# A change to a kernel

A Trainium2 kernel in raw Bass. Each change is traced through the code before it is run; then its result is given, and at the end why.

## The inputs

From the reference program:

~~~python
kernel_name = 'mk_seq_preln_d1_jaxref_r8_f1b352'
~~~

The reference program's inputs, by name, type and shape:

~~~text
L0_attn_x: float32 [8, 512, 128]
L0_attn_g: float32 [1]
L0_attn_uv_w: float32 [640, 128]
L0_attn_gamma: float32 [2, 128]
L0_attn_beta: float32 [2, 128]
L0_attn_w_rel: float32 [255]
L0_attn_o_w: float32 [128, 256]
L0_attn_res_scale: float32 [128]
L0_ffn_gamma: float32 [128]
L0_ffn_beta: float32 [128]
L0_ffn_Wr: float32 [128, 8]
L0_ffn_br: float32 [8]
L0_ffn_W1: float32 [8, 128, 512]
L0_ffn_b1: float32 [8, 512]
L0_ffn_W2: float32 [8, 512, 128]
L0_ffn_b2: float32 [8, 128]
~~~

## The kernel

This version passes the check below. Parts that the changes do not touch are left out, as marked.

~~~python
import concourse.bass as bass
from concourse import mybir
from contextlib import ExitStack
BATCH, L, D, S, E = 8, 512, 128, 128, 256
NE, F, TOPK = 8, 512, 2
P = 128
T = L // P
NT = BATCH * T
ROWS = BATCH * L
REGION = ROWS + P
SLOTS = NE * REGION + P
NSLOT = 8
NBLK = -(-(ROWS * TOPK // P + NE - 1) // NSLOT) * NSLOT
# ... lines 14 to 21 stand in the diff
    f32, u32, i32 = mybir.dt.float32, mybir.dt.uint32, mybir.dt.int32
    ALU = mybir.AluOpType
    ACT = mybir.ActivationFunctionType
    AX = mybir.AxisListType.X
    slots = nc.dram_tensor("slots", [SLOTS, RW], f32).ap()
# ... lines 27 to 30 left out
    with ctx:
        def sb(name, shape, dt=f32):
            return ctx.enter_context(nc.sbuf_tensor(name, shape, dt))
        def sem(name):
            return ctx.enter_context(nc.semaphore(name))
        def ps(name, shape):
            return ctx.enter_context(nc.psum_tensor(name, shape, f32))
        B_xT, B_m = ps("B_xT", [P, 512]), ps("B_m", [P, 512])
        B_uv, B_S, B_o = ps("B_uv", [P, 1024]), ps("B_S", [P, 2, 512]), ps("B_o", [P, 1024])
# ... lines 40 to 42 left out
        B_y = (B_o[:, 0:D], B_o[:, 512:512 + D])
        ident = sb("ident", [P, P])
        flip = sb("flip", [P, P])
        ones = sb("ones", [P, P])
        before = sb("before", [P, P])
# ... lines 48 to 54 stand in the diff
        dest = sb("dest", [P, TOPK, T])
        zrow = sb("zrow", [P, RW])
        uvw_raw = sb("uvw_raw", [P, 5, D])
        ow_raw = sb("ow_raw", [P, E])
# ... lines 59 to 71 stand in the diff
        br_rep = sb("br_rep", [P, NE])
# ... lines 73 to 83 stand in the diff
        st1 = sb("st1", [P, T, 6])
        mv1 = sb("mv1", [P, T, 2])
        c1 = sb("c1", [P, T])
# ... lines 87 to 92 stand in the diff
        xT = sb("xT", [P, L])
        th_u = sb("th_u", [P, 1024])
        th_b = sb("th_b", [P, L])
        th_v = sb("th_v", [P, 1024])
# ... lines 97 to 112 stand in the diff
        x1 = sb("x1", [P, T, D])
        st2 = sb("st2", [P, T, 6])
# ... lines 115 to 122 stand in the diff
        lg = sb("lg", [P, T, NE])
        mx = sb("mx", [P, T])
# ... lines 125 to 140 left out
        cnt = sb("cnt", [P, NE])
        cnt_i = sb("cnt_i", [P, NE], i32)
        nb_i = sb("nb_i", [P, NE], i32)
# ... lines 144 to 150 stand in the diff
        blk_s = sb("blk_s", [P, NBLK])
        blk_r = sb("blk_r", [P, NBLK])
# ... lines 153 to 158 left out
        h, hT = K[:, 0:2, :], K[:, 2:4, :]
        yd = sb("yd", [P, 2, D])
# ... lines 161 to 183 stand in the diff
        scattered = sem("scattered")
        cnt_ps, tab_step, tails = sem("count_ps"), sem("table_step"), sem("tails_zeroed")
        blk_loaded = [sem(f"blk_loaded{n}") for n in range(NSLOT)]
        blk_stored = [sem(f"blk_stored{n}") for n in range(NSLOT)]
        xbT_ps, xbT_ready = sem("xbT_ps"), sem("xbT_ready")
        h_ps, h_ready = sem("h_ps"), sem("h_ready")
        hT_ps, hT_ready = sem("hT_ps"), sem("hT_ready")
        y_ps, yd_ready, y_ready = sem("y_ps"), sem("yd_ready"), sem("y_ready")
# ... lines 192 to 197 left out
        def after(eng, s, value):
            if not isinstance(value, int) or value > 0:
                eng.wait_ge(s, value)
        def tok(b):
            return bass.ds(b * T, T)
# ... lines 203 to 219 left out
                yield n, n
        def slot_count(n, m):
# ... lines 222 to 233 stand in the diff
            sp.dma_start(W1s[:, :].rearrange("p (e f) -> p e f", e=NE),
                         W1.rearrange("e h f -> h e f")).then_inc(s_ld_w, 16)
            sp.dma_start(W2s[:, :].rearrange("p (e c d) -> p e c d", e=NE, c=T),
# ... lines 237 to 247 stand in the diff
            def load_block(n, k):
                row = sp.value_load(row_tab[0:1, bass.ds(n, 1)], min_val=0, max_val=SLOTS - P)
                sp.dma_start(xb[:, k, :], slots[bass.ds(row, P), :]).then_inc(blk_loaded[k], 16)
# ... lines 251 to 268 left out
        def _(pool):
            pool.memset(ones[:, :], 1.0).then_inc(s_pool0, 1)
            pool.memset(ident[:, :], 0.0).then_inc(s_pool0, 1)
            pool.memset(flip[:, :], 0.0).then_inc(s_pool0, 1)
            pool.memset(minus_half[:, :], -0.5).then_inc(s_pool0, 1)
            pool.memset(upto[:, :, :], 1.0).then_inc(s_pool0, 1)
# ... lines 275 to 286 stand in the diff
                               base=1 - P, pattern=[[1, P]], channel_multiplier=1).then_inc(s_pool0, 1)
            pool.affine_select(out=before[:, :], in_=ones[:, :], compare_op=ALU.is_gt, fill=0.0,
                               base=0, pattern=[[1, P]], channel_multiplier=-1).then_inc(s_pool0, 1)
            pool.affine_select(out=upto[:, :, :], in_=upto[:, :, :], compare_op=ALU.is_ge, fill=0.0,
                               base=0, pattern=[[1, NE], [-1, NE]], channel_multiplier=0).then_inc(s_pool0, 1)
            pool.memset(zrow[:, D:D + 1].bitcast(u32), NOWHERE).then_inc(s_pool0, 1)
            pool.wait_ge(s_pool0, POOL0)
            pool.dma_start(slots[NE * REGION:SLOTS, :], zrow[:, :]).then_inc(tails, 16)
            pool.wait_ge(s_ld_rep, 16 * 4)
            def ln1_pow(b):
                pool.wait_ge(ln1_var, b + 1)
                pool.tensor_tensor(rs1[:, :, :], pw1[:, :, :],
                                   minus_half[:, :].rearrange("p (a t) -> p a t", a=2),
                                   ALU.pow).then_inc(ln1_rstd, 1)
            def residual(b):
                pool.wait_ge(z_ready, b + 1)
                pool.tensor_tensor(z[:, :, :], z[:, :, :], res_rep[:, :].unsqueeze(1).broadcast_to([P, T, D]),
                                   ALU.mult).then_inc(res_step, 1)
                pool.wait_ge(res_step, 2 * b + 1)
                after(pool, x1_ready, b)
                pool.tensor_tensor(res[:, :, :], z[:, :, :], x_all[:, tok(b), :], ALU.add).then_inc(res_step, 1)
            def ln2_pow(b):
                pool.wait_ge(ln2_var, b + 1)
# ... lines 310 to 330 stand in the diff
                        c = k * T + t
                        pool.indirect_dma_start(
                            out=slots, out_offset=bass.IndirectOffsetOnAxis(ap=pos[:, c:c + 1], axis=0),
                            in_=rows[:, k, t, :], in_offset=None).then_inc(scattered, 16)
            for p, a, r in pipeline(pool):
# ... lines 336 to 338 left out
                    residual(p)
                if r is not None:
# ... lines 341 to 354 stand in the diff
                pool.indirect_dma_start(
                    out=y2, out_offset=bass.IndirectOffsetOnAxis(ap=xb[:, k, D:D + 1].bitcast(u32), axis=0),
# ... lines 357 to 362 left out
        def _(act):
            act.dma_start(w_row[:, 0:NREL], w_rel).then_inc(s_ld_skew, 16)
# ... lines 365 to 374 stand in the diff
            act.dma_start(w_long, w_row[:, :]).then_inc(s_ld_skew, 16)
            act.wait_ge(s_ld_skew, 32)
            act.dma_start(w_skew[:, :], bass.AP(tensor=w_long.tensor, offset=0,
                                                ap=[[1, P], [1, 7 * P]])).then_inc(s_ld_skew, 16)
            act.dma_start(res_rep[:, :], res_scale.partition_broadcast(P)).then_inc(s_ld_rep, 16)
            act.dma_start(fg_rep[:, :], ffn_gamma.partition_broadcast(P)).then_inc(s_ld_rep, 16)
            act.dma_start(fb_rep[:, :], ffn_beta.partition_broadcast(P)).then_inc(s_ld_rep, 16)
            act.dma_start(br_rep[:, :], br.partition_broadcast(P)).then_inc(s_ld_rep, 16)
            def evac_xT(b):
                act.wait_ge(xT_ps, b + 1)
# ... lines 385 to 391 stand in the diff
            def evac_xnT(b):
                act.wait_ge(xnT_ps, b + 1)
                after(act, logit_ps, b)
                nc.scalar.activation(xnT[:, :], B_m[:, :], ACT.Copy).then_inc(xnT_ready, 1)
# ... lines 396 to 410 stand in the diff
                    after(act, h_ps, n)
                    nc.scalar.activation(xbT[:, (m + 1) % 2, :], B_T[(m + 1) % 2], ACT.Copy).then_inc(xbT_ready, 1)
                if 0 <= m - 1 < NBLK:
                    act.wait_ge(hT_ps, n)
                    after(act, y_ps, n - 2)
                    nc.scalar.activation(hT[:, (m - 1) % 2, :], B_hT[(m - 1) % 2], ACT.Relu).then_inc(hT_ready, 1)
# ... lines 417 to 421 left out
        def _(te):
            te.wait_ge(s_pool0, POOL0)
            te.wait_ge(s_ld_uvw, 32)
            for c in range(4):
                last = nc.tensor.transpose(B_uv[:, c * P:(c + 1) * P], uvw_raw[:, c, :], ident[:, :])
            nc.tensor.transpose(B_uv[:, 4 * P:5 * P], uvw_raw[:, 4, :], ident[:, :])
# ... lines 428 to 455 stand in the diff
                last.then_inc(proj_ps, 1)
            def scores(b):
                te.wait_ge(rope_step, ROPE * (b + 1))
                for j in range(T):
                    after(te, s_evac, 4 * b + j - 1)
                    nc.tensor.matmul(B_S[:, j % 2, :], qk[:, 1, j * P:(j + 1) * P], qk[:, 0, :],
                                     start=True, stop=True).then_inc(s_ps, 1)
            def attend(b):
# ... lines 464 to 470 stand in the diff
                last.then_inc(av_ps, 1)
            def output(b):
                te.wait_ge(gated, b + 1)
                after(te, pos_step, POS * (b - 1) + 1)
                for t in range(T):
                    for c in range(2):
                        last = nc.tensor.matmul(B_m[:, t * P:(t + 1) * P], go[:, c, t * P:(t + 1) * P], owT[:, c, :],
                                                start=(c == 0), stop=(c == 1))
# ... lines 479 to 485 stand in the diff
            def router(b):
                te.wait_ge(xnT_ready, b + 1)
                for t in range(T):
                    last = nc.tensor.matmul(B_m[:, t * NE:(t + 1) * NE], xnT[:, t * P:(t + 1) * P], wr_sb[:, :],
                                            start=True, stop=True)
                last.then_inc(logit_ps, 1)
# ... lines 492 to 499 left out
                                        start=False, stop=True)
                last.then_inc(prefix_ps, 1)
# ... lines 502 to 540 stand in the diff
                    te.wait_ge(blk_loaded[(m + 1) % NSLOT], slot_count(n + 1, m + 1))
                    after(te, xbT_ready, n)
                    nc.tensor.transpose(B_T[(m + 1) % 2], xb[:, (m + 1) % NSLOT, 0:D], ident[:, :]).then_inc(xbT_ps, 1)
                if 0 <= m < NBLK:
                    w = te.value_load(w_tab[0:1, bass.ds(n, 1)], min_val=0, max_val=(NE - 1) * F)
                    te.wait_ge(xbT_ready, n + 1)
# ... lines 547 to 565 left out
        def _(dve):
            def chain(s, total, b):
                count = [0]
                def link(ins, wait=True):
                    count[0] += 1
                    assert count[0] <= total
                    ins.then_inc(s, 1)
                    if wait:
                        dve.wait_ge(s, total * b + count[0])
                return link
            tt, ts, stt = nc.vector.tensor_tensor, nc.vector.tensor_scalar, nc.vector.scalar_tensor_tensor
            cp, red = nc.vector.tensor_copy, nc.vector.tensor_reduce
# ... lines 578 to 600 stand in the diff
                for t in range(T):
                    last = nc.vector.bn_stats(st1[:, t, :], x_all[:, bass.ds(b * T + t, 1), :].rearrange("p a d -> p (a d)"))
                link(last)
                apart(dve)
                for t in range(T):
                    last = nc.vector.bn_aggr(mv1[:, t, :], st1[:, t, :])
                link(last)
                ts(pw1[:, 0, :], mv1[:, :, 1], EPS, None, ALU.add)
                link(ts(c1[:, :], mv1[:, :, 1], EPS * EPS, EPS ** 3, ALU.mult, ALU.add))
# ... lines 610 to 621 stand in the diff
                    last = ts(xs[:, t, :], x_all[:, bass.ds(b * T + t, 1), :].rearrange("p a d -> p (a d)"),
                              mv1[:, t, 0:1], rg[:, t:t + 1], ALU.subtract, ALU.mult)
                last.then_inc(xs_ready, 1)
# ... lines 625 to 655 stand in the diff
                tt(go[:, :, :], B_o[:, :].rearrange("p (c l) -> p c l", c=2),
                   u2[:, :].rearrange("p (c l) -> p c l", c=2), ALU.mult).then_inc(gated, 1)
            def ln2(b):
                link = chain(ln2_step, 2, b)
# ... lines 660 to 670 left out
                    last = nc.vector.bn_aggr(mv2[:, t, :], st2[:, t, :])
                link(last)
# ... lines 673 to 685 stand in the diff
                tne = [P, T, NE]
                link(tt(lg[:, :, :], B_m[:, 0:T * NE].rearrange("p (t e) -> p t e", t=T),
                        br_rep[:, :].unsqueeze(1).broadcast_to(tne), ALU.add))
                link(red(mx[:, :], lg[:, :, :], AX, ALU.max))
                link(tt(lm[:, :, :], lg[:, :, :], mx[:, :].unsqueeze(2).broadcast_to(tne), ALU.subtract), wait=False)
                dve.wait_ge(exp_done, b + 1)
                link(red(sm[:, :], ex[:, :, :], AX, ALU.add))
                link(nc.vector.reciprocal(ri[:, :], sm[:, :]))
                link(tt(pr[:, :, :], ex[:, :, :], ri[:, :].unsqueeze(2).broadcast_to(tne), ALU.mult))
                apart(dve)
                for t in range(T):
                    last = nc.vector.max(p8[:, t, :], pr[:, t, :])
                link(last)
                apart(dve)
                for t in range(T):
                    last = nc.vector.max_index(i8[:, t, :], p8[:, t, :], pr[:, t, :])
                link(last)
            def top(b):
                link = chain(top_step, TOP, b)
# ... lines 705 to 709 left out
            def positions(b):
                link = chain(pos_step, POS, b)
# ... lines 712 to 725 left out
            dve.wait_ge(s_dve0, 1)
# ... lines 727 to 750 stand in the diff
                if r is not None:
# ... lines 752 to 757 stand in the diff
            count = [0]
            def tab(ins):
                count[0] += 1
                ins.then_inc(tab_step, 1)
                dve.wait_ge(tab_step, count[0])
# ... lines 763 to 769 stand in the diff
            tab(tt(cumw[:, :, :], upto[:, :, :], nb[:, :].unsqueeze(1).broadcast_to([P, NE, NE]), ALU.mult))
# ... lines 771 to 777 left out
            tab(stt(blk_r2[:, :], blk_e[:, :], float(REGION), blk_r[:, :], ALU.mult, ALU.add))
# ... lines 779 to 801 stand in the diff
                    dve.wait_ge(h_ps, n + 1)
                    after(dve, hT_ps, n - 1)
                    tt(h[:, m % 2, :], B_h[m % 2], b1_rep[:, bass.ds(w, F)], ALU.add).then_inc(h_ready, 1)
# ... lines 805 to 811 stand in the diff
            dve.wait_ge(acc_ready, BATCH)
            for b in range(BATCH):
                dve.wait_ge(fin_loaded[b % 4], 16 * (b // 4 + 1))
                a = acc[:, b * T:(b + 1) * T, :]
                tt(a, a, fin[:, b % 4, :, 0, :], ALU.add).then_inc(fin_step, 1)
# ... lines 817 to 841 left out
~~~

## The check

Each version is built for the chip and then run in the instruction-level simulator with its race detector on. The run must end, and the outputs must be finite and agree with the reference within bounds. A version can fail by a data race, a semaphore race, a deadlock, NaN or inf, wrong values, a read of memory that it has not written, or a refusal by the build. The simulator fills memory that was never written with NaN and refuses most reads of bytes that still belong to an earlier tile. The race detector takes semaphore waits and drains, with what follows from them, as order. Queue order serves between TensorE's matmuls and transposes, except in the row-tile case below; on another engine it does not order a compute instruction's write after an earlier compute instruction's read, whatever the distance. It also counts as data races, when nothing orders them, two engines on one PSUM bank and 32-partition quadrant, reads included; two matmuls from different row tiles of one tiling mode into one bank and quadrant; and two Pool instructions in which different Q7 cores both read or both write the same 16 partitions, the cores being counted from each operand's start partition. A wait on an engine's compute instruction covers its earlier compute instructions. Most reads of SBUF or PSUM bytes last written under another tensor's name are refused, padding included.

## Change 1, to the kernel above

~~~diff
--- before.py
+++ after.py
@@ -14,8 +14,8 @@
 RW = D + 2
 NOWHERE = ROWS * TOPK + 808
 EPS = 1e-5
-POOL0, ROPE, SOFT, TOP, POS = 17, 4, 8, 3, 8
-TAIL_AT, TAB, C_ROW = 2, 16, 5
+POOL0, ROPE, SOFT, TOP, POS = 16, 3, 8, 3, 8
+TAIL_AT, TAB = 2, 16
 HALF = S // 2
 def build_layer(nc, x, g, uv_w, gamma, beta, w_rel, o_w, res_scale, ffn_gamma, ffn_beta,
                 Wr, br, W1, b1, W2, b2, rope_cos, rope_sin, out):
@@ -48,7 +48,6 @@
         minus_half = sb("minus_half", [P, 2 * T])
         iota8 = sb("iota8", [P, NE])
         region8 = sb("region8", [P, NE])
-        tail8 = sb("tail8", [P, NE])
         upto = sb("upto", [P, NE, NE])
         blk_id = sb("blk_id", [P, NBLK])
         blk128 = sb("blk128", [P, NBLK])
@@ -59,13 +58,11 @@
         uvT = sb("uvT", [P, 5 * P])
         owT = sb("owT", [P, 2, D])
         G = sb("G", [P, 7 * P])
-        gb = sb("gb", [P, 2, 2, 2])
+        gb = sb("gb", [P, 2, 2])
+        g_half = sb("g_half", [P, 2])
         g_col = sb("g_col", [P, 1])
         cosT = sb("cosT", [P, L])
         sinT = sb("sinT", [P, L])
-        RA = sb("RA", [P, 2, L])
-        RB = sb("RB", [P, 2, L])
-        RC = sb("RC", [P, 2, L])
         res_rep = sb("res_rep", [P, D])
         fg_rep = sb("fg_rep", [P, D])
         fb_rep = sb("fb_rep", [P, D])
@@ -73,11 +70,11 @@
         wr_sb = sb("wr_sb", [P, NE])
         W1s = sb("W1s", [P, NE * F])
         W2s = sb("W2s", [P, NE * F])
-        b2_row = sb("b2_row", [1, NE * D])
+        b2_rep = sb("b2_rep", [P, NE, D])
         b1_rows = sb("b1_rows", [NE * T, P])
         b1T = sb("b1T", [P, NE * T])
-        c_sum = sb("c_sum", [1, D])
-        d_rep = sb("d_rep", [P, NE * D])
+        c_sum = sb("c_sum", [P, D])
+        d_rep = sb("d_rep", [P, NE, D])
         x_all = sb("x_all", [P, NT, D])
         b1_rep = x_all[:, :, :].rearrange("p t d -> p (t d)")
         acc = sb("acc", [P, NT, D])
@@ -87,6 +84,7 @@
         pw1 = sb("pw1", [P, 2, T])
         rs1 = sb("rs1", [P, 2, T])
         rg = sb("rg", [P, T])
+        mr1 = sb("mr1", [P, T])
         xs = sb("xs", [P, T, D])
         z = sb("z", [P, T, D])
         res = sb("res", [P, T, D])
@@ -97,16 +95,15 @@
         u2 = sb("u2", [P, 1024])
         v2 = sb("v2", [P, T, E])
         base2 = sb("base2", [P, L])
-        bsw = sb("bsw", [P, L])
+        gbase = sb("gbase", [P, 2, L])
+        gswap = sb("gswap", [P, 2, L])
         t1 = sb("t1", [P, 2, L])
-        tmpR = t1
         w_row = th_u[0:1, 0:2 * L - 1]
         w_skew = th_v[:, 0:7 * P]
         t2 = sb("t2", [P, 2, L])
-        t3 = sb("t3", [P, 2, L])
         qk = sb("qk", [P, 2, L])
-        c_row = t1[0:1, :, :].rearrange("p k l -> p (k l)").rearrange("p (e d) -> p e d", e=NE)
-        d_row = t3[0:1, :, :].rearrange("p k l -> p (k l)").rearrange("p (e d) -> p e d", e=NE)
+        c_rep = gbase[:, :, :].rearrange("p k l -> p (k l)").rearrange("p (e d) -> p e d", e=NE)
+        s_rel = sb("s_rel", [P, 2, L])
         s_sb = sb("s_sb", [P, 2, L])
         K = sb("K", [P, T, L])
         go = sb("go", [P, 2, L])
@@ -115,8 +112,9 @@
         mv2 = sb("mv2", [P, T, 2])
         pw2 = sb("pw2", [P, 2, T])
         rs2 = sb("rs2", [P, 2, T])
+        sc2 = sb("sc2", [P, T])
+        mr2 = sb("mr2", [P, T])
         xs2 = sb("xs2", [P, T, D])
-        y = sb("y", [P, T, D])
         xg2 = sb("xg2", [P, T, D])
         rows = sb("rows", [P, TOPK, T, RW])
         xnT = sb("xnT", [P, L])
@@ -144,7 +142,7 @@
         nb = sb("nb", [P, NE])
         cumw = sb("cumw", [P, NE, NE])
         cum = sb("cum", [P, NE])
-        tail_pos = sb("tail_pos", [P, NE], u32)
+        tail_pos = sb("tail_pos", [P, NE], i32)
         ge = sb("ge", [P, NBLK, NE])
         gen = sb("gen", [P, NBLK, NE])
         blk_e = sb("blk_e", [P, NBLK])
@@ -161,23 +159,23 @@
         yb = u2[:, :].rearrange("p (n d) -> p n d", n=NSLOT)
         fin = W1s[:, :].rearrange("p (n t k d) -> p n t k d", n=4, t=T, k=TOPK)
         s_dve0 = sem("setup_dve_step")
-        s_ld_uvw, s_ld_small, s_ld_skew = sem("uvw_loaded"), sem("small_loaded"), sem("skew_loaded")
+        s_ld_uvw, s_ld_b1, s_ld_small, s_ld_skew = sem("uvw_loaded"), sem("b1_loaded"), sem("small_loaded"), sem("skew_loaded")
         s_w_row, s_ld_rope, s_ld_rep, s_ld_w = sem("bias_row_filled"), sem("rope_loaded"), sem("rep_loaded"), sem("experts_loaded")
         s_pool0 = sem("pool_constants")
         s_wT_ps, s_wT = sem("weights_transposed_psum"), sem("weights_transposed")
-        s_rt = sem("rope_tables_step")
-        s_c_ps, s_c = sem("c_psum"), sem("c_step")
+        s_gh = sem("g_half_ready")
+        s_b1_ps, s_b1, s_c_ps, s_c = sem("b1T_ps"), sem("b1T_ready"), sem("c_ps"), sem("c_step")
         x_loaded = sem("x_loaded")
         ln1_step, ln1_var, ln1_rstd = sem("ln1_step"), sem("ln1_var"), sem("ln1_rstd")
-        rg_ready, xs_ready, z_ready, res_step = sem("rg_ready"), sem("xs_ready"), sem("z_ready"), sem("res_step")
+        mr1_ready, rg_ready, xs_ready, z_ready, res_step = sem("mr1_ready"), sem("rg_ready"), sem("xs_ready"), sem("z_ready"), sem("res_step")
         xT_ps, xT_ready = sem("xT_ps"), sem("xT_ready")
         proj_ps, tanh_done, silu_done = sem("proj_ps"), sem("tanh_done"), sem("silu_done")
-        bsw_ready, rope_step = sem("bsw_ready"), sem("rope_step")
-        s_ps, s_evac, k_ready = sem("scores_ps"), sem("scores_biased"), sem("k_ready")
+        scaled, rope_step = sem("base_scaled"), sem("rope_step")
+        s_ps, s_evac, k_step = sem("scores_ps"), sem("scores_biased"), sem("k_step")
         av_ps, gated, ow_ps, x1_ready = sem("av_ps"), sem("gated"), sem("ow_ps"), sem("x1_ready")
         ln2_step, ln2_var, ln2_rstd = sem("ln2_step"), sem("ln2_var"), sem("ln2_rstd")
-        ln2_done = sem("ln2_done")
-        xn_step, acc_ready = sem("xn_step"), sem("acc_ready")
+        sc2_ready, xs2_ready, acc_ready = sem("sc2_ready"), sem("xs2_ready"), sem("acc_ready")
+        xn_step, xn_copied = sem("xn_step"), sem("xn_copied")
         xnT_ps, xnT_ready, logit_ps = sem("xnT_ps"), sem("xnT_ready"), sem("logit_ps")
         soft_step, exp_done = sem("softmax_step"), sem("exp_done")
         top_step, prefix_ps, pos_step = sem("top_step"), sem("prefix_ps"), sem("pos_step")
@@ -222,12 +220,13 @@
             return 16 * (m // NSLOT + 1) + 16 // NSLOT * (n - m)
         @block.sync
         def _(sp):
-            sp.dma_start(uvw_raw[:, :, :], uv_w.rearrange("(c p) d -> p c d", p=P)).then_inc(s_ld_uvw, 16)
             def load_x(b):
                 sp.dma_start(x_all[:, b * T:(b + 1) * T, :],
                              x[b, :, :].rearrange("(t p) d -> p t d", p=P)).then_inc(x_loaded, 16)
                 sp.wait_ge(x_loaded, 16 * (b + 1))
             load_x(0)
+            sp.dma_start(uvw_raw[:, :, :], uv_w.rearrange("(c p) d -> p c d", p=P)).then_inc(s_ld_uvw, 16)
+            sp.dma_start(b1_rows[:, :], b1.rearrange("e (c p) -> (e c) p", p=P)).then_inc(s_ld_b1, 16)
             sp.dma_start(cosT[:, :], rope_cos).then_inc(s_ld_rope, 16)
             sp.dma_start(sinT[:, :], rope_sin).then_inc(s_ld_rope, 16)
             load_x(1)
@@ -237,11 +236,15 @@
                          W2.rearrange("e (c p) d -> p e c d", p=P)).then_inc(s_ld_w, 16)
             for b in range(2, BATCH):
                 load_x(b)
-            sp.dma_start(b1_rows[:, :], b1.rearrange("e (c p) -> (e c) p", p=P)).then_inc(s_ld_w, 16)
-            sp.dma_start(b2_row[:, :], b2.rearrange("e d -> (e d)").unsqueeze(0)).then_inc(s_ld_w, 16)
+            sp.dma_start(b2_rep[:, :, :].rearrange("p e d -> p (e d)"),
+                         b2.rearrange("e d -> (e d)").partition_broadcast(P)).then_inc(s_ld_w, 16)
             sp.wait_ge(res_step, 2 * BATCH)
             sp.wait_ge(xs_ready, BATCH)
-            sp.dma_start(b1_rep, b1.rearrange("e f -> (e f)").partition_broadcast(P)).then_inc(s_ld_w, 16)
+            sp.dma_start(b1_rep, b1.rearrange("e f -> (e f)").partition_broadcast(P)).then_inc(s_ld_b1, 16)
+            sp.wait_ge(tab_step, TAIL_AT)
+            for e in range(NE):
+                row = sp.value_load(tail_pos[0:1, e:e + 1], min_val=0, max_val=SLOTS - 2 * P)
+                sp.dma_start(slots[bass.ds(row, P), :], zrow[:, :]).then_inc(tails, 16)
             sp.wait_ge(scattered, 16 * TOPK * T * BATCH)
             sp.wait_ge(tails, 16 * (NE + 1))
             sp.wait_ge(tab_step, TAB)
@@ -275,12 +278,11 @@
             pool.memset(zrow[:, :], 0.0).then_inc(s_pool0, 1)
             pool.iota(iota8[:, :], [[1, NE]], 0, 0, allow_small_or_imprecise_dtypes=True).then_inc(s_pool0, 1)
             pool.iota(region8[:, :], [[REGION, NE]], 0, 0, allow_small_or_imprecise_dtypes=True).then_inc(s_pool0, 1)
-            pool.iota(tail8[:, :], [[REGION, NE]], 0, 1, allow_small_or_imprecise_dtypes=True).then_inc(s_pool0, 1)
             pool.iota(blk_id[:, :], [[1, NBLK]], 0, 0, allow_small_or_imprecise_dtypes=True).then_inc(s_pool0, 1)
             pool.iota(blk128[:, :], [[P, NBLK]], 0, 0, allow_small_or_imprecise_dtypes=True).then_inc(s_pool0, 1)
             pool.iota(dest[:, :, :], [[1, TOPK], [TOPK * P, T]], 0, TOPK,
                       allow_small_or_imprecise_dtypes=True).then_inc(s_pool0, 1)
-            pool.wait_ge(s_pool0, 12)
+            pool.wait_ge(s_pool0, 11)
             pool.affine_select(out=ident[:, :], in_=ident[:, :], compare_op=ALU.not_equal, fill=1.0,
                                base=0, pattern=[[-1, P]], channel_multiplier=1).then_inc(s_pool0, 1)
             pool.affine_select(out=flip[:, :], in_=flip[:, :], compare_op=ALU.not_equal, fill=1.0,
@@ -310,21 +312,17 @@
                 pool.tensor_tensor(rs2[:, :, :], pw2[:, :, :],
                                    minus_half[:, :].rearrange("p (a t) -> p a t", a=2),
                                    ALU.pow).then_inc(ln2_rstd, 1)
-            def rows_and_acc(b):
-                pool.wait_ge(ln2_done, 2 * b + 1)
+            def rows_of(b):
+                pool.wait_ge(xs2_ready, b + 1)
                 pool.tensor_tensor(xg2[:, :, :], xs2[:, :, :], fg_rep[:, :].unsqueeze(1).broadcast_to([P, T, D]),
                                    ALU.mult).then_inc(xn_step, 1)
-                pool.wait_ge(xn_step, 3 * b + 1)
+                pool.wait_ge(xn_step, 2 * b + 1)
                 after(pool, scattered, 16 * TOPK * T * b)
-                for k in range(TOPK):
-                    pool.tensor_tensor(rows[:, k, :, 0:D], xg2[:, :, :],
-                                       fb_rep[:, :].unsqueeze(1).broadcast_to([P, T, D]),
-                                       ALU.add).then_inc(xn_step, 1)
-                pool.wait_ge(ln2_done, 2 * b + 2)
-                pool.tensor_tensor(acc[:, tok(b), :], x1[:, :, :], y[:, :, :], ALU.add).then_inc(acc_ready, 1)
+                pool.tensor_tensor(rows[:, 0, :, 0:D], xg2[:, :, :],
+                                   fb_rep[:, :].unsqueeze(1).broadcast_to([P, T, D]), ALU.add).then_inc(xn_step, 1)
             def scatter(b):
                 pool.wait_ge(pos_step, POS * (b + 1))
-                pool.wait_ge(xn_step, 3 * (b + 1))
+                pool.wait_ge(xn_copied, b + 1)
                 apart(pool)
                 for k in range(TOPK):
                     for t in range(T):
@@ -341,14 +339,9 @@
                     scatter(r)
                 if a is not None:
                     ln2_pow(a)
-                    rows_and_acc(a)
+                    rows_of(a)
                 if p is not None and a is not None:
                     residual(p)
-            pool.wait_ge(tab_step, TAIL_AT)
-            for e in range(NE):
-                pool.indirect_dma_start(
-                    out=slots, out_offset=bass.IndirectOffsetOnAxis(ap=tail_pos[:, e:e + 1], axis=0),
-                    in_=zrow[:, :], in_offset=None).then_inc(tails, 16)
             def put(n, k):
                 pool.wait_ge(y_ready, n + 1)
                 apart(pool)
@@ -365,10 +358,7 @@
             act.dma_start(ow_raw[:, :], o_w).then_inc(s_ld_uvw, 16)
             with nc.allow_non_contiguous_dma(reason="512 words, once"):
                 for n, w in enumerate((gamma, beta)):
-                    wt = w.rearrange("k s -> s k")
-                    act.dma_start(gb[:, n, 0, :], wt).then_inc(s_ld_small, 16)
-                    act.dma_start(gb[0:HALF, n, 1, :], wt[HALF:S, :]).then_inc(s_ld_small, 16)
-                    act.dma_start(gb[HALF:S, n, 1, :], wt[0:HALF, :]).then_inc(s_ld_small, 16)
+                    act.dma_start(gb[:, n, :], w.rearrange("k s -> s k")).then_inc(s_ld_small, 16)
                 act.dma_start(g_col[:, :], g.partition_broadcast(P)).then_inc(s_ld_small, 16)
                 act.dma_start(wr_sb[:, :], Wr).then_inc(s_ld_small, 16)
             act.wait_ge(s_w_row, 1)
@@ -385,7 +375,7 @@
                 after(act, proj_ps, 3 * b)
                 nc.scalar.activation(xT[:, :], B_xT[:, :], ACT.Copy).then_inc(xT_ready, 1)
             def tanhs(b):
-                for n, (th, ps) in enumerate(((th_u, B_uv), (th_b, B_xT), (th_v, B_uv))):
+                for n, (th, ps) in enumerate(((th_b, B_xT), (th_u, B_uv), (th_v, B_uv))):
                     act.wait_ge(proj_ps, 3 * b + n + 1)
                     after(act, silu_done, 3 * b + n - 2)
                     nc.scalar.activation(th[:, :], ps[:, :], ACT.Tanh, scale=0.5).then_inc(tanh_done, 1)
@@ -396,15 +386,58 @@
             def exps(b):
                 act.wait_ge(soft_step, SOFT * b + 3)
                 nc.scalar.activation(ex[:, :, :], lm[:, :, :], ACT.Exp).then_inc(exp_done, 1)
+            def tile_affine(outs, ins, scale, bias):
+                for t in range(T):
+                    last = nc.scalar.activation(outs(t), ins(t), ACT.Identity, bias=bias[:, t:t + 1],
+                                                scale=scale[:, t:t + 1])
+                return last
+            def first_norm(b):
+                act.wait_ge(mr1_ready, b + 1)
+                after(act, res_step, 2 * b - 1)
+                tile_affine(lambda t: z[:, t, :], lambda t: x_all[:, bass.ds(b * T + t, 1), :].rearrange("p a d -> p (a d)"),
+                            rs1[:, 0, :], mr1).then_inc(z_ready, 1)
+            def squares(b, j):
+                act.wait_ge(s_evac, 4 * b + j + 1)
+                after(act, k_step, 8 * b + 2 * j - 2)
+                nc.scalar.activation(s_rel[:, j % 2, :], s_sb[:, j % 2, :], ACT.Relu).then_inc(k_step, 1)
+                if j == 0:
+                    after(act, av_ps, b)
+                act.wait_ge(k_step, 8 * b + 2 * j + 1)
+                nc.scalar.activation(K[:, j, :], s_rel[:, j % 2, :], ACT.Square).then_inc(k_step, 1)
+            def scale_base(b):
+                act.wait_ge(s_gh, 1)
+                act.wait_ge(silu_done, 3 * b + 1)
+                after(act, rope_step, ROPE * b - 1)
+                for k in range(2):
+                    nc.scalar.activation(gbase[:, k, :], base2[:, :], ACT.Identity, bias=gb[:, 1, k:k + 1],
+                                         scale=g_half[:, k:k + 1]).then_inc(scaled, 1)
+                for k in range(2):
+                    for lo, hi in ((0, HALF), (HALF, 0)):
+                        nc.scalar.activation(gswap[lo:lo + HALF, k, :], base2[hi:hi + HALF, :], ACT.Identity,
+                                             bias=gb[hi:hi + HALF, 1, k:k + 1],
+                                             scale=g_half[hi:hi + HALF, k:k + 1]).then_inc(scaled, 1)
+            def residual_of_ffn(b):
+                act.wait_ge(sc2_ready, b + 1)
+                tile_affine(lambda t: acc[:, bass.ds(b * T + t, 1), :].rearrange("p a d -> p (a d)"),
+                            lambda t: x1[:, t, :], sc2, mr2).then_inc(acc_ready, 1)
+            def copy_rows(b):
+                act.wait_ge(xn_step, 2 * b + 2)
+                nc.scalar.activation(rows[:, 1, :, 0:D], rows[:, 0, :, 0:D], ACT.Copy).then_inc(xn_copied, 1)
             for p, a, r in pipeline(act):
+                if a is not None:
+                    for j in range(T):
+                        squares(a, j)
                 if r is not None:
                     evac_xnT(r)
-                if p is not None:
-                    evac_xT(p)
-                if r is not None:
                     exps(r)
                 if p is not None:
+                    first_norm(p)
+                    evac_xT(p)
                     tanhs(p)
+                    scale_base(p)
+                if a is not None:
+                    residual_of_ffn(a)
+                    copy_rows(a)
             for n, m in over_blocks(act, -1):
                 if m + 1 < NBLK:
                     act.wait_ge(xbT_ps, n + 2)
@@ -428,28 +461,43 @@
             for c in range(2):
                 last = nc.tensor.transpose(B_uv[:, 640 + c * P:768 + c * P], ow_raw[:, c * P:(c + 1) * P], ident[:, :])
             last.then_inc(s_wT_ps, 1)
-            te.wait_ge(s_ld_skew, 48)
-            for s in range(7):
-                d = 6 - s
-                last = nc.tensor.matmul(B_o[:, s * P:(s + 1) * P], w_skew[:, d * P:(d + 1) * P], flip[:, :],
-                                        start=True, stop=True)
-            last.then_inc(s_wT_ps, 1)
-            te.wait_ge(s_wT, 2)
+            te.wait_ge(s_ld_b1, 16)
+            nc.tensor.transpose(B_m[:, 0:NE * T], b1_rows[:, :], ident[0:NE * T, 0:NE * T]).then_inc(s_b1_ps, 1)
+            te.wait_ge(s_wT, 1)
+            def bias_window():
+                te.wait_ge(s_ld_skew, 48)
+                for s in range(7):
+                    d = 6 - s
+                    last = nc.tensor.matmul(B_o[:, s * P:(s + 1) * P], w_skew[:, d * P:(d + 1) * P], flip[:, :],
+                                            start=True, stop=True)
+                last.then_inc(s_wT_ps, 1)
+            def expert_constants():
+                te.wait_ge(s_ld_w, 16 * 3)
+                te.wait_ge(s_b1, 1)
+                te.wait_ge(silu_done, 3 * BATCH)
+                for e in range(NE):
+                    for c in range(T):
+                        last = nc.tensor.matmul(B_uv[:, e * D:(e + 1) * D],
+                                                b1T[:, e * T + c:e * T + c + 1].broadcast_to([P, P]),
+                                                W2s[:, (e * T + c) * D:(e * T + c + 1) * D],
+                                                start=(c == 0), stop=(c == T - 1))
+                last.then_inc(s_c_ps, 1)
             def transpose_x(b):
                 te.wait_ge(xs_ready, b + 1)
-                after(te, silu_done, 3 * b - 1)
+                after(te, silu_done, 3 * b - 2)
                 for t in range(T):
                     last = nc.tensor.transpose(B_xT[:, t * P:(t + 1) * P], xs[:, t, :], ident[:, :])
                 last.then_inc(xT_ps, 1)
-            def project(b):
+            def project_u(b):
                 te.wait_ge(xT_ready, b + 1)
                 after(te, silu_done, 3 * b)
+                nc.tensor.matmul(B_xT[:, :], uvT[:, 4 * P:5 * P], xT[:, :], start=True, stop=True).then_inc(proj_ps, 1)
                 for c in range(2):
                     last = nc.tensor.matmul(B_uv[:, c * 512:(c + 1) * 512], uvT[:, c * P:(c + 1) * P], xT[:, :],
                                             start=True, stop=True)
                 last.then_inc(proj_ps, 1)
-                nc.tensor.matmul(B_xT[:, :], uvT[:, 4 * P:5 * P], xT[:, :], start=True, stop=True).then_inc(proj_ps, 1)
-                te.wait_ge(silu_done, 3 * b + 1)
+            def project_v(b):
+                te.wait_ge(silu_done, 3 * b + 2)
                 for t in range(T):
                     last = nc.tensor.matmul(B_uv[:, t * E:(t + 1) * E], xT[:, t * P:(t + 1) * P], uvT[:, E:2 * E],
                                             start=True, stop=True)
@@ -464,7 +512,7 @@
                 te.wait_ge(silu_done, 3 * b + 3)
                 after(te, gated, b)
                 for j in range(T):
-                    te.wait_ge(k_ready, 4 * b + j + 1)
+                    te.wait_ge(k_step, 8 * b + 2 * j + 2)
                     for c in range(2):
                         last = nc.tensor.matmul(B_o[:, c * 512:(c + 1) * 512], v2[:, j, c * P:(c + 1) * P],
                                                 K[:, j, :], start=(j == 0), stop=(j == T - 1))
@@ -479,7 +527,7 @@
                 last.then_inc(ow_ps, 1)
             def transpose_xn(b):
                 te.wait_ge(x1_ready, b + 1)
-                te.wait_ge(xn_step, 3 * b + 2)
+                te.wait_ge(xn_step, 2 * b + 2)
                 for t in range(T):
                     last = nc.tensor.transpose(B_m[:, t * P:(t + 1) * P], rows[:, 0, t, 0:D], ident[:, :])
                 last.then_inc(xnT_ps, 1)
@@ -502,39 +550,29 @@
             for p, a, r in pipeline(te):
                 if a is not None:
                     scores(a)
+                if p is None and a is None:
+                    expert_constants()
                 if r is not None:
                     transpose_xn(r)
+                    router(r)
+                if a is not None:
+                    attend(a)
                 if p is not None:
                     transpose_x(p)
                 if r is not None:
-                    router(r)
-                if a is not None:
-                    attend(a)
-                if r is not None:
                     prefix(r)
                 if p is not None:
-                    project(p)
+                    project_u(p)
                 if a is not None:
                     output(a)
+                if p is not None:
+                    project_v(p)
+                if p is not None and a is None:
+                    bias_window()
             te.wait_ge(pos_step, POS * BATCH)
             nc.tensor.matmul(B_m[:, 0:NE], ones[:, :], selcum[:, :], start=True, stop=True).then_inc(cnt_ps, 1)
-            te.wait_ge(s_ld_w, 16 * 5)
-            te.wait_ge(silu_done, 3 * BATCH)
-            nc.tensor.transpose(B_xT[:, 0:NE * T], b1_rows[:, :], ident[0:NE * T, 0:NE * T]).then_inc(s_c_ps, 1)
-            te.wait_ge(s_c, 1)
-            for e in range(NE):
-                for c in range(T):
-                    last = nc.tensor.matmul(B_uv[0:1, e * D:(e + 1) * D], b1T[:, e * T + c:e * T + c + 1],
-                                            W2s[:, (e * T + c) * D:(e * T + c + 1) * D],
-                                            start=(c == 0), stop=(c == T - 1))
-            last.then_inc(s_c_ps, 1)
-            te.wait_ge(s_c, C_ROW)
-            for n in range(2):
-                last = nc.tensor.matmul(B_o[:, n * 512:(n + 1) * 512], ones[0:1, :],
-                                        t3[0:1, :, :].rearrange("p k l -> p (k l)")[:, n * 512:(n + 1) * 512],
-                                        start=True, stop=True)
-            last.then_inc(s_c_ps, 1)
-            te.wait_ge(s_c, C_ROW + 1)
+            te.wait_ge(s_ld_b1, 32)
+            te.wait_ge(s_c, 4)
             te.wait_ge(tab_step, TAB)
             for n, m in over_blocks(te, -1):
                 if m + 1 < NBLK:
@@ -578,23 +616,28 @@
             nc.vector.memset(selcum[:, :], 0.0).then_inc(s_dve0, 1)
             dve.wait_ge(s_ld_skew, 16)
             cp(w_row[:, NREL:], w_row[:, NREL - 1:NREL].broadcast_to([1, 2 * L - 1 - NREL])).then_inc(s_w_row, 1)
-            dve.wait_ge(s_ld_small, 16 * 8)
-            dve.wait_ge(s_ld_rope, 32)
-            count = [0]
-            def rt(ins):
-                count[0] += 1
-                ins.then_inc(s_rt, 1)
-                dve.wait_ge(s_rt, count[0])
-            for k in range(2):
-                rt(ts(RA[:, k, :], cosT[:, :], gb[:, 0, 0, k:k + 1], 0.5, ALU.mult, ALU.mult))
-                rt(ts(RB[:, k, :], sinT[:, :], gb[:, 0, 1, k:k + 1], 0.5, ALU.mult, ALU.mult))
-                rt(ts(tmpR[:, k, :], cosT[:, :], gb[:, 1, 0, k:k + 1], None, ALU.mult))
-                rt(stt(RC[:, k, :], sinT[:, :], gb[:, 1, 1, k:k + 1], tmpR[:, k, :], ALU.mult, ALU.add))
-            dve.wait_ge(s_wT_ps, 1)
-            cp(uvT[:, :], B_uv[:, 0:640]).then_inc(s_rt, 1)
-            cp(owT[:, :, :], B_uv[:, 640:896].rearrange("p (c d) -> p c d", c=2)).then_inc(s_wT, 1)
-            dve.wait_ge(s_wT_ps, 2)
-            cp(G[:, :], B_o[:, 0:7 * P]).then_inc(s_wT, 1)
+            dve.wait_ge(s_ld_small, 16 * 4)
+            ts(g_half[:, :], gb[:, 0, :], 0.5, None, ALU.mult).then_inc(s_gh, 1)
+            def weights():
+                dve.wait_ge(s_wT_ps, 1)
+                cp(uvT[:, :], B_uv[:, 0:640])
+                cp(owT[:, :, :], B_uv[:, 640:896].rearrange("p (c d) -> p c d", c=2)).then_inc(s_wT, 1)
+                dve.wait_ge(s_b1_ps, 1)
+                ts(b1T[:, :], B_m[:, 0:NE * T], 0.0, None, ALU.max).then_inc(s_b1, 1)
+            def bias_window():
+                dve.wait_ge(s_wT_ps, 2)
+                cp(G[:, :], B_o[:, 0:7 * P]).then_inc(s_wT, 1)
+                dve.wait_ge(s_wT, 2)
+            def expert_constants():
+                dve.wait_ge(s_c_ps, 1)
+                def link(ins, n):
+                    ins.then_inc(s_c, 1)
+                    dve.wait_ge(s_c, n)
+                link(tt(c_rep, B_uv[:, :].rearrange("p (e d) -> p e d", e=NE), b2_rep[:, :, :], ALU.add), 1)
+                link(red(c_sum[:, :], c_rep.rearrange("p e d -> p d e"), AX, ALU.add), 2)
+                link(tt(d_rep[:, :, :], b2_rep[:, :, :], c_rep, ALU.subtract), 3)
+                link(tt(d_rep[:, :, :], d_rep[:, :, :], c_sum[:, :].unsqueeze(1).broadcast_to([P, NE, D]),
+                        ALU.add), 4)
             def ln1_stats(b):
                 link = chain(ln1_step, 3, b)
                 dve.wait_ge(x_loaded, 16 * b + 16)
@@ -610,12 +653,9 @@
                 tt(pw1[:, 1, :], mv1[:, :, 1], c1[:, :], ALU.max).then_inc(ln1_var, 1)
             def ln1_apply(b):
                 dve.wait_ge(ln1_rstd, b + 1)
+                after(dve, z_ready, b)
+                stt(mr1[:, :], mv1[:, :, 0], -1.0, rs1[:, 0, :], ALU.mult, ALU.mult).then_inc(mr1_ready, 1)
                 ts(rg[:, :], rs1[:, 1, :], g_col[:, :], None, ALU.mult).then_inc(rg_ready, 1)
-                after(dve, res_step, 2 * b - 1)
-                for t in range(T):
-                    last = ts(z[:, t, :], x_all[:, bass.ds(b * T + t, 1), :].rearrange("p a d -> p (a d)"),
-                              mv1[:, t, 0:1], rs1[:, 0, t:t + 1], ALU.subtract, ALU.mult)
-                last.then_inc(z_ready, 1)
                 dve.wait_ge(rg_ready, b + 1)
                 after(dve, xT_ps, b)
                 for t in range(T):
@@ -625,31 +665,26 @@
             def silu(b):
                 after(dve, av_ps, b)
                 after(dve, gated, b)
-                after(dve, rope_step, ROPE * b)
-                for n, (o, th, ps) in enumerate(((u2[:, :], th_u, B_uv), (base2[:, :], th_b, B_xT),
+                after(dve, scaled, 6 * b)
+                for n, (o, th, ps) in enumerate(((base2[:, :], th_b, B_xT), (u2[:, :], th_u, B_uv),
                                                  (v2[:, :, :].rearrange("p t e -> p (t e)"), th_v, B_uv))):
                     dve.wait_ge(tanh_done, 3 * b + n + 1)
                     stt(o, th[:, :], 1.0, ps[:, :], ALU.add, ALU.mult).then_inc(silu_done, 1)
             def rope(b):
                 link = chain(rope_step, ROPE, b)
                 both = [P, 2, L]
-                dve.wait_ge(silu_done, 3 * b + 2)
-                cp(bsw[0:HALF, :], base2[HALF:S, :])
-                cp(bsw[HALF:S, :], base2[0:HALF, :]).then_inc(bsw_ready, 1)
-                link(tt(t1[:, :, :], RA[:, :, :], base2[:, :].unsqueeze(1).broadcast_to(both), ALU.mult), wait=False)
-                dve.wait_ge(bsw_ready, b + 1)
-                link(tt(t2[:, :, :], RB[:, :, :], bsw[:, :].unsqueeze(1).broadcast_to(both), ALU.mult))
-                link(tt(t3[:, :, :], t2[:, :, :], RC[:, :, :], ALU.add))
+                dve.wait_ge(s_ld_rope, 32)
+                dve.wait_ge(scaled, 6 * b + 2)
+                link(tt(t1[:, :, :], gbase[:, :, :], cosT[:, :].unsqueeze(1).broadcast_to(both), ALU.mult), wait=False)
+                dve.wait_ge(scaled, 6 * b + 6)
+                link(tt(t2[:, :, :], gswap[:, :, :], sinT[:, :].unsqueeze(1).broadcast_to(both), ALU.mult))
                 after(dve, s_ps, 4 * b)
-                link(tt(qk[:, :, :], t1[:, :, :], t3[:, :, :], ALU.add), wait=False)
-            def kernel_values(b, j):
+                link(tt(qk[:, :, :], t1[:, :, :], t2[:, :, :], ALU.add), wait=False)
+            def bias_scores(b, j):
                 dve.wait_ge(s_ps, 4 * b + j + 1)
+                after(dve, k_step, 8 * b + 2 * j - 3)
                 stt(s_sb[:, j % 2, :], B_S[:, j % 2, :], 1.0, G[:, (3 - j) * P:(3 - j) * P + L],
                     ALU.mult, ALU.add).then_inc(s_evac, 1)
-                dve.wait_ge(s_evac, 4 * b + j + 1)
-                if j == 0:
-                    after(dve, av_ps, b)
-                stt(K[:, j, :], s_sb[:, j % 2, :], 0.0, s_sb[:, j % 2, :], ALU.max, ALU.mult).then_inc(k_ready, 1)
             def gate(b):
                 dve.wait_ge(av_ps, b + 1)
                 after(dve, ow_ps, b)
@@ -673,13 +708,12 @@
                 ts(pw2[:, 0, :], mv2[:, :, 1], EPS, None, ALU.add)
                 ts(pw2[:, 1, :], mv2[:, :, 1], 1.0 + EPS, EPS * EPS, ALU.mult, ALU.add).then_inc(ln2_var, 1)
                 dve.wait_ge(ln2_rstd, b + 1)
-                after(dve, xn_step, 3 * b)
+                ts(sc2[:, :], rs2[:, 0, :], 1.0, None, ALU.add)
+                stt(mr2[:, :], mv2[:, :, 0], -1.0, rs2[:, 0, :], ALU.mult, ALU.mult).then_inc(sc2_ready, 1)
+                after(dve, xn_step, 2 * b)
                 for t in range(T):
                     last = ts(xs2[:, t, :], x1[:, t, :], mv2[:, t, 0:1], rs2[:, 1, t:t + 1], ALU.subtract, ALU.mult)
-                last.then_inc(ln2_done, 1)
-                for t in range(T):
-                    last = ts(y[:, t, :], x1[:, t, :], mv2[:, t, 0:1], rs2[:, 0, t:t + 1], ALU.subtract, ALU.mult)
-                last.then_inc(ln2_done, 1)
+                last.then_inc(xs2_ready, 1)
             def softmax(b):
                 link = chain(soft_step, SOFT, b)
                 dve.wait_ge(logit_ps, b + 1)
@@ -727,24 +761,18 @@
             dve.wait_ge(s_pool0, POOL0)
             dve.wait_ge(s_ld_rep, 16 * 4)
             for p, a, r in pipeline(dve):
-                if p is not None and a is None:
-                    ln1_stats(p)
-                    ln1_apply(p)
-                    silu(p)
-                    rope(p)
-                    continue
                 if a is not None:
-                    kernel_values(a, 0)
-                    kernel_values(a, 1)
+                    for j in range(T):
+                        bias_scores(a, j)
                 if p is not None:
                     ln1_stats(p)
-                if a is not None:
-                    kernel_values(a, 2)
-                    kernel_values(a, 3)
+                if r is not None:
+                    softmax(r)
                 if p is not None:
                     ln1_apply(p)
+                if p is not None and a is None:
+                    weights()
                 if r is not None:
-                    softmax(r)
                     top(r)
                 if a is not None:
                     gate(a)
@@ -752,6 +780,9 @@
                     positions(r)
                 if p is not None:
                     silu(p)
+                if p is not None and a is None:
+                    bias_window()
+                if p is not None:
                     rope(p)
                 if a is not None:
                     ln2(a)
@@ -763,7 +794,7 @@
                 return count[0]
             dve.wait_ge(cnt_ps, 1)
             tab(cp(cnt[:, :], B_m[:, 0:NE]))
-            assert tab(tt(tail_pos[:, :], cnt[:, :], tail8[:, :], ALU.add)) == TAIL_AT
+            assert tab(tt(tail_pos[:, :], cnt[:, :], region8[:, :], ALU.add)) == TAIL_AT
             tab(ts(cnt_i[:, :], cnt[:, :], float(P - 1), None, ALU.add))
             tab(ts(nb_i[:, :], cnt_i[:, :], 7, None, ALU.arith_shift_right))
             tab(cp(nb[:, :], nb_i[:, :]))
@@ -779,23 +810,8 @@
             tab(ts(row_tab[:, :], blk_r2[:, :], float(NE * REGION), None, ALU.min))
             tab(ts(w_tab[:, :], blk_e[:, :], float(NE - 1), float(F), ALU.min, ALU.mult))
             assert tab(ts(d_tab[:, :], blk_e[:, :], float(NE - 1), float(D), ALU.min, ALU.mult)) == TAB
-            dve.wait_ge(s_c_ps, 1)
-            ts(b1T[:, :], B_xT[:, 0:NE * T], 0.0, None, ALU.max).then_inc(s_c, 1)
-            dve.wait_ge(s_c_ps, 2)
-            count[0] = 1
-            def cst(ins):
-                count[0] += 1
-                ins.then_inc(s_c, 1)
-                dve.wait_ge(s_c, count[0])
-                return count[0]
-            b2v = b2_row[:, :].rearrange("p (e d) -> p e d", e=NE)
-            cst(tt(c_row[:, :, :], B_uv[0:1, :].rearrange("p (e d) -> p e d", e=NE), b2v, ALU.add))
-            cst(red(c_sum[:, :], c_row[:, :, :].rearrange("p e d -> p d e"), AX, ALU.add))
-            cst(tt(d_row[:, :, :], b2v, c_row[:, :, :], ALU.subtract))
-            assert cst(tt(d_row[:, :, :], d_row[:, :, :], c_sum[:, :].unsqueeze(1).broadcast_to([1, NE, D]),
-                          ALU.add)) == C_ROW
-            dve.wait_ge(s_c_ps, 3)
-            cst(cp(d_rep[:, :], B_o[:, :]))
+            expert_constants()
+            dve.wait_ge(s_ld_b1, 32)
             for n, m in over_blocks(dve, 0):
                 if 0 <= m < NBLK:
                     w = dve.value_load(w_tab[0:1, bass.ds(n, 1)], min_val=0, max_val=(NE - 1) * F)
@@ -805,7 +821,7 @@
                 if 0 <= m - 2 < NBLK:
                     d = dve.value_load(d_tab[0:1, bass.ds(n - 2, 1)], min_val=0, max_val=(NE - 1) * D)
                     dve.wait_ge(y_ps, n - 1)
-                    tt(yd[:, m % 2, :], B_y[m % 2], d_rep[:, bass.ds(d, D)], ALU.add).then_inc(yd_ready, 1)
+                    tt(yd[:, m % 2, :], B_y[m % 2], d_rep[:, :, :].rearrange("p e d -> p (e d)")[:, bass.ds(d, D)], ALU.add).then_inc(yd_ready, 1)
                     dve.wait_ge(yd_ready, n - 1)
                     ts(yb[:, (m - 2) % NSLOT, :], yd[:, m % 2, :], xb[:, (m - 2) % NSLOT, D + 1:D + 2], None,
                        ALU.mult).then_inc(y_ready, 1)
~~~

### Trace

1. Hunks in order.
- Constants: POOL0 16, ROPE 3, C_ROW gone.
- Buffers: tail8, RA/RB/RC, bsw, t3 and y go. g_half, mr1, gbase, gswap, s_rel, sc2, mr2, b2_rep come; gb becomes [P,2,2]; c_rep views gbase. `w_row` (view of th_u) and `w_skew` (view of th_v) stay.
- Semaphores: s_ld_b1, s_gh, s_b1, mr1_ready, scaled, k_step, sc2_ready, xs2_ready, xn_copied.
- SP: b1_rows on s_ld_b1, b2 broadcast, tail rows written through registers.
- Pool: one iota fewer, acc and the second rows add leave.
- ScalarE: first norm, relu/square, base scaling, acc, rows copy; tanh order becomes b, u, v.
- TensorE: b1 transpose at setup; the skew matmuls become `bias_window()` after `project_v`; expert constants move into the pipeline; project is split.
- VectorE: weights(), bias_window(), expert_constants(), rope in 3 steps, bias_scores.

2. Pool counts. Ahead of the wait stand ones, ident, flip, minus_half, upto, zrow, iota8, region8, blk_id, blk128, dest: 11, matching `pool.wait_ge(s_pool0, 11)`. Four affine_selects and the zrow bitcast memset make 16. Closed.

3. Small loads: gamma, beta, g, Wr give 64, matching `16 * 4`. `s_gh` follows that wait on VectorE, and `scale_base` waits for it, so the gb bias and g_half are both written before they are read. The swap halves read partitions hi of base2, gb and g_half and write partitions lo, which equals the former sinT × swapped-gamma form plus swapped beta. Closed.

4. Rope counts. `scaled` rises 6 per batch: 2 for gbase, 4 for gswap. VectorE waits 6b+2, then 6b+6. Links: t1=1, t2=2, qk=3. The next write of gbase waits `ROPE * b - 1`: for b=1 that is 2, so t1 and t2 have read. For b=7 it is 20 = 3·6+2. base2 is rewritten only after `scaled, 6 * b`. Closed.

5. K chain. Batch b, tile j: relu gives 8b+2j+1, square 8b+2j+2. `bias_scores` waits 8b+2j-3, which is the relu of j-2, the last reader of that s_sb half. Relu waits 8b+2j-2, the square of j-2, the last reader of that s_rel half. Attend waits 8b+2j+2. For b=0, j=0 both back-waits vanish; for b=7, j=3 they are 59 and 60. Closed.

6. Does z get overwritten while Pool's second residual add still reads it? `first_norm` itself waits only 2b-1, the multiply. It also waits mr1_ready b+1, which VectorE issues after ln1_rstd b+1. That increment comes from Pool's ln1_pow(b); its call line is left out, so the transitive order cannot be shown from print. Nothing is claimed from it.

7. Setup in trip one (p=0, a=None) on TensorE: uvw and ow transposes, b1 transpose, `te.wait_ge(s_wT, 1)`, then transpose_x(0), project_u(0), project_v(0), `bias_window()`. VectorE: ln1_stats(0), ln1_apply(0), weights() (s_wT to 1, s_b1 to 1), silu(0), bias_window(), rope(0). ScalarE: first_norm(0), evac_xT(0), tanhs(0), scale_base(0). project_v waits silu_done 2, supplied after tanh_done 2, which needs proj_ps 2 from project_u. VectorE's bias_window waits s_wT_ps 2, given by TensorE after project_v. No cycle.

8. Who holds the skew matrix? `w_skew = th_v[:, 0:7 * P]`: columns 0 to 895 of th_v's 1024. The writer is the third skew DMA (`act.dma_start(w_skew[:, :], ...)`, s_ld_skew to 48). The readers are the seven matmuls `w_skew[:, d * P:(d + 1) * P]`. Previously these ran before `te.wait_ge(s_wT, 2)`, ahead of any projection, so every tanh came later. Does any wait still hold the tanh back?

9. ScalarE's write of th_v in batch 0 is the third trip of `tanhs`, n=2: `act.wait_ge(proj_ps, 3)`, then `after(act, silu_done, 0)`, which emits nothing. proj_ps reaches 3 on the last matmul of project_v(0). On TensorE the bias_window matmuls come after that matmul. So the increment that releases the tanh sits on a matmul ahead of the first read of w_skew and covers none of the seven reads.

10. Is there another path? Ahead in ScalarE's stream stand waits on mr1_ready, xT_ps, proj_ps 1, 2 and 3, s_w_row and `act.wait_ge(s_ld_skew, 32)`. None is s_wT_ps 2 or s_wT 2. The one waiter for s_wT_ps 2 is VectorE's bias_window, after silu(0), which itself needs tanh_done 3: the tanh therefore precedes that waiter. Nothing puts the seven reads before the write of th_v. Nor does ScalarE wait for s_ld_skew 48.

11. Could the order be the reverse, write always before read? No semaphore joins the tanh's completion to the matmuls either: `bias_window` waits only s_ld_skew 48. The engines run independent instruction streams joined only by semaphores, as the Trainium skill's overview says. So ScalarE writes th_v against TensorE reads of the same columns, with no order either way. Were the tanh to land first, G would also be built from activations.

12. th_u and `w_row`: the last reader is the w_long DMA, and ScalarE waits s_ld_skew 32 before going on, so the u tanh is safe.

13. Remaining places. b1_rep over x_all: SP waits res_step 16 and xs_ready 8, and residual waited z_ready, so first_norm has read. rows copy: xn_step 2b+2 follows Pool's wait on scattered, and scatter waits xn_copied. Tail rows: the largest is 7·4224+4096 = 33664 = SLOTS-2P, in bounds. expert_constants waits silu_done 24 before B_uv is reused. x1's overwrite guard lies in lines left out.

14. Weighing: the moved skew matmuls read a buffer that aliases th_v, while the first batch's v tanh is released by project_v just ahead of them. This stands on every schedule, in the first trip, before any wrong value can reach an output. No refusal by the build and no deadlock was found ahead of it. The forecast is a data race on th_v between ScalarE's tanh and the skew matrix's DMA write or TensorE's reads.

Verdict before the run: it fails with a data race (chance of passing: 4 in 100).

### Result

The version failed with a data race.

~~~text
RaceCondition: Single-core race (core 0)
WRITE(th_v) without proper synchronization with prior op READ(th_v) which is PE instruction #20, but this WRITE is only synchronized with PE instructions through #19.
Prior Instruction I-1357 :  PE Matmult wait:S[skew_loaded]>=48 out=[dt.float32@B_o_set:[[1024, 128], [1, 128]]] in=[dt.float32@flip_set:[[128, 128], [1, 128]], dt.float32@th_v_set+768:[[1024, 128], [1, 128]]] start_tensor_calc=True stop_tensor_calc=True tile_size=(128, 128) tile_position=(0, 0) 
Current Instruction I-853 : ACT Activation wait:S[proj_ps]>=3 out=[dt.float32@th_v_set:[[1024, 128], [1, 1024]]] in=[dt.float32@B_uv_set:[[1024, 128], [1, 1024]], 0, 0.5, 0] func=ActivationFunctionType.Tanh  update:S[tanh_done]++1
~~~

## Trying a fix

Step 9 found it. PE #19 ends project_v(0) and raises proj_ps to 3; PE #20 is the first skew matmul, d = 6, hence th_v+768. The Activation is the n=2 tanh. The seven matmuls must precede the matmul that releases it.

~~~diff
--- before.py
+++ after.py
@@ -566,8 +566,8 @@
                 if a is not None:
                     output(a)
+                if p is not None and a is None:
+                    bias_window()
                 if p is not None:
                     project_v(p)
-                if p is not None and a is None:
-                    bias_window()
             te.wait_ge(pos_step, POS * BATCH)
             nc.tensor.matmul(B_m[:, 0:NE], ones[:, :], selcum[:, :], start=True, stop=True).then_inc(cnt_ps, 1)
~~~

The wait for proj_ps 3 now covers the seven reads and, through TensorE's wait for skew_loaded 48, the DMA write of th_v. The tanhs for b and u need only proj_ps 1 and 2, and all three skew DMAs are issued before ScalarE's loop, so no cycle appears. No count changes. A hidden second fault, such as the moved tail writes against the scatters or a guard in left-out lines, is the main risk. Chance of passing: 77 in 100.

The patched version stopped with an error in the simulator.

~~~text
RuntimeError: Attempt to update semaphore #159 tails_zeroed but it's being used by a software dma
~~~

### A second try, on top of the first

The first try's cause stands: the th_v race is gone, and a fault that it hid now shows. Semaphore #159 is `tails_zeroed`, the variable `tails`. Two kinds of DMA raise it: Pool's `pool.dma_start(slots[NE * REGION:SLOTS, :], ...)`, a software DMA, and the eight tail DMAs that the change moved from Pool's indirect form to `sp.dma_start`, which are hardware DMAs. The simulator refuses the second kind on a semaphore that the first has used. The repair must leave one kind. Issuing the zeroing of the last rows from SP beside the other eight does so without a new semaphore, and keeps the count 16 * (NE + 1). SP has waited there for tab_step 2, behind VectorE's wait for POOL0, so zrow is filled. No other printed semaphore mixes Pool DMAs with SP or ScalarE ones.

~~~diff
--- before.py
+++ after.py
@@ -243,4 +243,5 @@
             sp.dma_start(b1_rep, b1.rearrange("e f -> (e f)").partition_broadcast(P)).then_inc(s_ld_b1, 16)
             sp.wait_ge(tab_step, TAIL_AT)
+            sp.dma_start(slots[NE * REGION:SLOTS, :], zrow[:, :]).then_inc(tails, 16)
             for e in range(NE):
                 row = sp.value_load(tail_pos[0:1, e:e + 1], min_val=0, max_val=SLOTS - 2 * P)
@@ -294,5 +295,4 @@
             pool.memset(zrow[:, D:D + 1].bitcast(u32), NOWHERE).then_inc(s_pool0, 1)
             pool.wait_ge(s_pool0, POOL0)
-            pool.dma_start(slots[NE * REGION:SLOTS, :], zrow[:, :]).then_inc(tails, 16)
             pool.wait_ge(s_ld_rep, 16 * 4)
             def ln1_pow(b):
~~~

All nine increments of tails now come from SP's queue, one plus eight, so the wait for 144 is still met. The last rows lie outside every region, so the later write meets no scatter, and the block loads wait for tails. An unprinted wait for tails inside the pipeline would deadlock, which is unlikely. The remaining risk is a race between the tail writes and indirect scatters, or a later fault in the block phase. Chance of passing: 77 in 100.

The patched version passed the check.

The patched version passed, which confirms the order for th_v and the single kind of DMA on `tails`; it was not run on a chip. Both faults are cured. Given up are project_v(0)'s freedom to start before the skewed bias has loaded, and the early zeroing of the last rows, which now waits for tab_step 2. The first try's run, with the first patch alone, shows that the second patch was still needed. No other printed place needs mending.

## Why change 1 failed

The rule is that engines run in parallel and synchronize only through semaphores. Before the change, `te.wait_ge(s_wT, 2)` stood between the seven skew matmuls and every projection, so each tanh came after the reads. A chip could be harmed too: the tanh may overwrite columns still to be read and spoil G, though the damage depends on timing (not run).

The second fault has its own rule: in this simulator a semaphore that a software DMA raises may not also be raised by a hardware DMA. Nothing printed shows that a chip would fail on it, so for this fault the patch is shown only to satisfy the simulator. The Trainium skill's DMA page says which is which: Pool issues the software kind, SP and ScalarE the hardware kind. Before the change all nine DMAs on `tails` came from Pool.

The trace in hindsight. Steps 8 to 10 decided the first fault, and they hold: the proj_ps release stands ahead of the seven reads, with no other wait on ScalarE's path. The message names the matmul read alone.

The trace did not see the second fault. Step 1 notes that the tail rows are written through registers from SP, and step 13 checks their bounds, but neither asks which engine still raises `tails`. Pool's one plain DMA was left on it.

Recounted: POOL0 11+4+1=16; scaled 6 per batch; k_step 59 and 60; tail row 7·4224+4096=33664, and SLOTS-2P=33920-256=33664.

Step 6 left z open on an unprinted ln1_pow call, and step 13 left x1's guard open. The patched version keeps both as they are and passes, so for the checker they are settled.

To carry over. When a change moves the readers of a buffer that is a view of another tensor past the instruction whose increment releases that tensor's writer, check that some wait of the writer still covers the moved reads. When it moves DMAs to another engine, check that every DMA left on their semaphore is of the same kind, software or hardware.
